# Tile pipeline moved two slots earlier, with paired row scatters and a faster finish to the expert weight split

A Trainium2 kernel in raw Bass, reviewed for correctness before it was run.

## The reference

~~~python
import numpy as np
import jax
import jax.numpy as jnp
def _softmax(x, axis=-1):
    return jax.nn.softmax(x, axis=axis)
def _gelu(x):
    return jax.nn.gelu(x, approximate=True)
def _silu(x):
    return jax.nn.silu(x)
def _sigmoid(x):
    return jax.nn.sigmoid(x)
def _layernorm(x, axis=-1, eps=1e-05):
    m = jnp.mean(x, axis=axis, keepdims=True)
    v = jnp.var(x, axis=axis, keepdims=True)
    return (x - m) / jnp.sqrt(v + eps)
def _scatter_add(tgt, idx, src, axis=0):
    return tgt.at[idx].add(src)
def _segment_sum(src, seg, n):
    return jax.ops.segment_sum(src, seg, n)
kernel_name = 'mk_adj_ffn_d1_adj_r2_02df37'
def setup_inputs(seed: int=0):
    np.random.seed(seed)
    _w = jnp.asarray
    def _rec_inputs():
        import jax
        import jax.numpy as jnp
        _gk = jax.random.key(seed)
        x = -0.0002928 + 1 * jax.random.normal(jax.random.fold_in(_gk, 1), (128, 128, 256), jnp.float32)
        _a = jax.random.bernoulli(jax.random.fold_in(_gk, 2), 0.03125, (128, 128, 128))
        _a = jnp.logical_or(_a, jnp.swapaxes(_a, -1, -2))
        _a = jnp.logical_or(_a, jnp.eye(128, dtype=bool))
        _af = _a.astype(jnp.float32)
        _af = _af * jax.random.uniform(jax.random.fold_in(_gk, 3), (128, 128, 128), jnp.float32, 0.05, 1)
        adj = _af
        return (x, adj)
    x, adj = _rec_inputs()
    def _L0_gnn_setup():
        import jax, jax.numpy as jnp
        import numpy as np
        B, N, DIN, DOUT, K = (4, 1024, 256, 256, 3)
        key = jax.random.key(seed)
        ks = jax.random.split(key, 8)
        X = jax.random.normal(ks[0], (B, N, DIN), dtype=jnp.float32)
        A = jax.random.uniform(ks[1], (B, N, N), dtype=jnp.float32)
        Wv = jax.random.normal(ks[2], (DIN, DOUT), dtype=jnp.float32) * 0.02
        bv = jax.random.normal(ks[3], (DOUT,), dtype=jnp.float32) * 0.02
        aw = jax.random.normal(ks[4], (2 * DOUT, 1), dtype=jnp.float32) * 0.05
        ab = jax.random.normal(ks[5], (1,), dtype=jnp.float32) * 0.05
        Wk = jax.random.normal(ks[6], (K, DIN, DOUT), dtype=jnp.float32) * 0.02
        bk = jax.random.normal(ks[7], (K, DOUT), dtype=jnp.float32) * 0.02
        return {'X': X, 'A': A, 'Wv': Wv, 'bv': bv, 'aw': aw, 'ab': ab, 'Wk': Wk, 'bk': bk}
    _L0_gnn_all = _L0_gnn_setup()
    _L0_gnn_in = {k: v for k, v in _L0_gnn_all.items() if k in ('Wv', 'bv', 'aw', 'ab', 'Wk', 'bk')}
    del _L0_gnn_all
    def _L0_ffn_setup():
        import jax, jax.numpy as jnp
        import numpy as np
        CAPACITY_FACTOR = 1.2
        key = jax.random.key(seed)
        k1, k2, k3 = jax.random.split(key, 3)
        B, S, D, E = (8, 2048, 256, 16)
        x = jax.random.normal(k1, (B, S, D), dtype=jnp.float32)
        switch_w = jax.random.normal(k2, (E, D), dtype=jnp.float32) * 0.02
        switch_b = jnp.zeros((E,), dtype=jnp.float32)
        expert_w = jax.random.normal(k3, (E, D, D), dtype=jnp.float32) * 0.02
        expert_b = jnp.zeros((E, D), dtype=jnp.float32)
        return {'x': x, 'switch_w': switch_w, 'switch_b': switch_b, 'expert_w': expert_w, 'expert_b': expert_b}
    _L0_ffn_all = _L0_ffn_setup()
    _L0_ffn_in = {k: v for k, v in _L0_ffn_all.items() if k in ('switch_w', 'switch_b', 'expert_w', 'expert_b')}
    del _L0_ffn_all
    return {'x': x, 'adj': adj, 'L0_gnn_Wv': _L0_gnn_in['Wv'], 'L0_gnn_bv': _L0_gnn_in['bv'], 'L0_gnn_aw': _L0_gnn_in['aw'], 'L0_gnn_ab': _L0_gnn_in['ab'], 'L0_gnn_Wk': _L0_gnn_in['Wk'], 'L0_gnn_bk': _L0_gnn_in['bk'], 'L0_ffn_switch_w': _L0_ffn_in['switch_w'], 'L0_ffn_switch_b': _L0_ffn_in['switch_b'], 'L0_ffn_expert_w': _L0_ffn_in['expert_w'], 'L0_ffn_expert_b': _L0_ffn_in['expert_b']}
def reference(x, adj, L0_gnn_Wv, L0_gnn_bv, L0_gnn_aw, L0_gnn_ab, L0_gnn_Wk, L0_gnn_bk, L0_ffn_switch_w, L0_ffn_switch_b, L0_ffn_expert_w, L0_ffn_expert_b):
    import jax
    import jax.numpy as jnp
    def _L0_gnn_ref(X, A, Wv, bv, aw, ab, Wk, bk):
        import jax, jax.numpy as jnp
        import numpy as np
        B, N, DIN, DOUT, K = (4, 1024, 256, 256, 3)
        d = Wv.shape[1]
        Xw = X @ Wv + bv
        sj = Xw @ aw[:d, 0]
        si = Xw @ aw[d:, 0]
        e = jax.nn.leaky_relu(sj[:, None, :] + si[:, :, None] + ab[0], negative_slope=0.2)
        alpha_matrix = A * jnp.exp(e)
        transition = alpha_matrix / (jnp.sum(alpha_matrix, axis=-1, keepdims=True) + 1e-12)
        H = jnp.zeros(X.shape[:-1] + (d,), dtype=X.dtype)
        Xk = X
        for k in range(Wk.shape[0]):
            H = H + Xk @ Wk[k] + bk[k]
            Xk = jnp.einsum('bij,bjd->bid', transition, Xk)
        return jax.nn.relu(H)
    def _L0_ffn_ref(x, switch_w, switch_b, expert_w, expert_b):
        import jax, jax.numpy as jnp
        import numpy as np
        CAPACITY_FACTOR = 1.2
        B, S, D = x.shape
        E = switch_w.shape[0]
        N = B * S
        xf = x.reshape(N, D)
        logits = xf @ switch_w.T + switch_b
        probs = jax.nn.softmax(logits, axis=-1)
        route_probs = jnp.max(probs, axis=-1)
        routes = jnp.argmax(probs, axis=-1)
        oh = jax.nn.one_hot(routes, E, dtype=jnp.int32)
        pos = jnp.take_along_axis(jnp.cumsum(oh, axis=0), routes[:, None], axis=1)[:, 0] - 1
        capacity = int(CAPACITY_FACTOR * N / E)
        keep = pos < capacity
        buf = jnp.zeros((E, capacity, D), dtype=xf.dtype).at[routes, pos].set(xf)
        y = jnp.einsum('ecd,efd->ecf', buf, expert_w) + expert_b[:, None, :]
        gathered = y[routes, jnp.minimum(pos, capacity - 1)]
        out = jnp.where(keep[:, None], gathered, xf) * route_probs[:, None]
        return out.reshape(B, S, D)
    x = x + _L0_gnn_ref(_layernorm(x, axis=-1), adj, L0_gnn_Wv, L0_gnn_bv, L0_gnn_aw, L0_gnn_ab, L0_gnn_Wk, L0_gnn_bk)
    x = x + _L0_ffn_ref(_layernorm(x, axis=-1), L0_ffn_switch_w, L0_ffn_switch_b, L0_ffn_expert_w, L0_ffn_expert_b)
    return x
_drawn_inputs = setup_inputs
def setup_inputs(seed=0):
    import zlib
    import numpy as np
    out = dict(_drawn_inputs(seed))
    spreads = {'L0_ffn_switch_b': (0.0, 0.1), 'L0_ffn_expert_b': (0.0, 0.772)}
    factors = {'L0_gnn_Wv': 3.259, 'L0_gnn_bv': 8.0, 'L0_gnn_aw': 3.327}
    for name, (base, spread) in spreads.items():
        noise = np.random.default_rng([zlib.crc32(name.encode()), seed]).standard_normal(out[name].shape)
        drawn = base * np.exp(spread * noise) if base else spread * noise
        out[name] = jnp.asarray(drawn.astype(out[name].dtype))
    for name, factor in factors.items():
        out[name] = (out[name] * factor).astype(out[name].dtype)
    return out
~~~

## The kernel before

This version passed the check below.

Parts that the change does not touch are left out, as marked.

~~~python
from contextlib import ExitStack
import concourse.bass as bass
from concourse import mybir
P = 128
ALU = mybir.AluOpType
ACT = mybir.ActivationFunctionType
F32 = mybir.dt.float32
F32R = mybir.dt.float32r
BF16 = mybir.dt.bfloat16
U32 = mybir.dt.uint32
I32 = mybir.dt.int32
AX_X = mybir.AxisListType.X
EPS = 1e-5
ROW_EPS = 1e-12
SLOPE = 0.2
CAPACITY_FACTOR = 1.2
BODY = 16
G = 4
FILL_AT = 1
NOWHERE = 1.0e6
LAG_X1 = 2
LAG_XFT = 3
LAG_ROUTE = 7
LAG_OUT = 10
LEAD_STATS = 7
LEAD_X0 = 2
LEAD_XT = 1
FIRST_STEP = 4
LAG_TILE = 16
REST = 2
def graph_then_experts(nc, x, adj, WvT, bv, aw, ab, Wk, bk, swT, sb_, ewT, eb, out):
    B, N, D = x.shape
    KT = D // P
    E = swT.shape[1]
    TOK = B * N
    CAP = int(CAPACITY_FACTOR * TOK / E)
    TILES = P * E
    TOP = E * CAP + E - 1
    ROWS = E * (P + CAP)
    TILE_U = E * P
    ROW = D + 4
    NMR, RSTD, PROB, TOKEN = D, D + 1, D + 2, D + 3
    NV = 4
    W0C = D + NV
    PASSES = B // BODY
    RB, RI, RY = 4, 8, 8
    EPP = 2
    NB = BODY // G
    NG = B // G
    WOVEN = B + 1 - FIRST_STEP * G - LAG_TILE
    STEPPED = (NG - FIRST_STEP) * G
    LASTS = 2 * E - 1
    NT = STEPPED + LASTS
    assert N == P and Wk.shape[0] == 3 and B % BODY == 0 and G == 4
    rowbuf = nc.dram_tensor("rowbuf", [ROWS, ROW], F32, kind="Internal").ap()
    parts = nc.dram_tensor("parts", [2, E, D], F32R, kind="Internal").ap()
    with ExitStack() as ctx:
        def sb(name, shape, dt=F32):
            return ctx.enter_context(nc.sbuf_tensor(name, shape, dt))
        def psum(name):
            return ctx.enter_context(nc.psum_tensor(name, [P, 512], F32))
        def sem(name):
            return ctx.enter_context(nc.semaphore(name))
# ... lines 64 to 109 left out
        ain = sb("ain", [P, BODY, N])
        rows = sb("rows", [P, BODY, ROW])
        rin = sb("rin", [P, RI, ROW])
        od = sb("od", [P, 2 * G, D])
# ... lines 114 to 239 left out
        s_pos = sem("s_pos")
        s_slot = sem("s_slot")
        s_tok = sem("s_tok")
        s_odw = sem("s_odw")
        s_ewh = sem("s_ewh")
# ... lines 245 to 257 left out
        block = ctx.enter_context(nc.Block())
        def phase_a(eng, slot_fn, first, last):
            def run(it, lo, hi):
                for k in range(lo, hi):
                    slot_fn(it, k)
            run(0, first, BODY)
            for it in range(1, PASSES - 1):
                run(it, 0, BODY)
            run(PASSES - 1, 0, BODY + last)
        def valid(it, rel):
            return not isinstance(it, int) or 0 <= it * BODY + rel < B
        def ge(eng, s, value):
            if not isinstance(value, int) or value > 0:
                eng.wait_ge(s, value)
        def alone(eng):
            eng.sem_inc(s_passed, 1)
        def bat(it, rel):
            return it * NB + rel // G
        def xr(i):
            return 2 + i % 2 if i < WOVEN else i % RB
        def before_in(i):
            return max((j for j in range(max(0, i - RB), i) if xr(j) == xr(i)), default=-1)
        def step_of(i):
            return min(i // G, STEPPED // G) + 1
        def woven(it, k):
            i = it * BODY + k - FIRST_STEP * G - LAG_TILE
            return i if 0 <= i < WOVEN else None
        def tailed(it, k):
            i = it * BODY + k - (B + 1 + REST) + WOVEN
            return i if i >= WOVEN else None
        fill = rin[:, RI - 1, :]
        ewh_f = ewh[:].rearrange("p e t f -> p (e t f)")
        ewl_f = ewl[:].rearrange("p e t f -> p (e t f)")
        ewr_f = ewr[:].rearrange("p e t f -> p (e t f)")
        EW = KT * D
        def piece_at(it, k):
            m = it * BODY + k - 1
            return m if 0 <= m < E * KT else None
        def piece(w, m):
            return w[:, m * D:(m + 1) * D]
        def staged(m):
            return ewr_f[:, m % (EPP * KT) * D:(m % (EPP * KT) + 1) * D]
        @block.sync
        def _(sp):
            xd = x.rearrange("(c g) n d -> c n g d", g=G)
            ad = adj.rearrange("(c g) n m -> c n g m", g=G)
            outd = out.rearrange("(c g) n d -> c n g d", g=G)
            def load(c, q):
                sp.dma_start(xin[:, q * G:(q + 1) * G, :], xd[c]).then_inc(d_x[q], 16)
                sp.dma_start(ain[:, q * G:(q + 1) * G, :], ad[c]).then_inc(d_a[q], 16)
            def load_expert(e):
                if e >= EPP:
                    sp.wait_ge(s_ewl, (e - EPP + 1) * KT)
                sp.dma_start(ewr[:, e % EPP], ewT[e].rearrange("(t p) f -> p t f", p=P)).then_inc(d_ew[e % EPP], 16)
            sp.dma_start(xin[:, 0:G, :], xd[0]).then_inc(d_x[0], 16)
            sp.dma_start(wvt, WvT.rearrange("(t p) d -> p t d", p=P)).then_inc(d_v, 16)
            sp.dma_start(awt[:], aw.rearrange("p (h t) -> p h t", h=2)).then_inc(d_v, 16)
            sp.dma_start(bvt[:], bv).then_inc(d_v, 16)
            sp.dma_start(abt[:], ab.rearrange("(a o) -> a o", a=1).to_broadcast([P, 1])).then_inc(d_v, 16)
            for r in range(2):
                sp.dma_start(bkr[r:r + 1, :, :], bk.rearrange("(a k) d -> a k d", a=1)).then_inc(d_w, 16)
            for kt in range(KT):
                ks = slice(kt * P, (kt + 1) * P)
                sp.dma_start(w12r[:, kt, 0:D], Wk[2, ks, :]).then_inc(d_w, 16)
                sp.dma_start(w12r[:, kt, D:2 * D], Wk[1, ks, :]).then_inc(d_w, 16)
                sp.dma_start(w0r[:, kt, 0:D], Wk[0, ks, :]).then_inc(d_w, 16)
            sp.dma_start(xin[:, G:2 * G, :], xd[1]).then_inc(d_x[1], 16)
            sp.dma_start(ain[:, 0:G, :], ad[0]).then_inc(d_a[0], 16)
# ... lines 326 to 346 left out
            def load_tile(i):
                if i >= RI:
                    sp.wait_ge(b_fin, i - RI + 1)
                first = sp.value_load(tab_row[0:1, i:i + 1], min_val=0, max_val=TOP)
                sp.dma_start(rin[:, i % RI, :], rowbuf[bass.ds(first, P, E), :]).then_inc(d_row[i % RI], 16)
            def load_step(c):
                sp.wait_ge(d_scat[c % NB], 16 * G * (c // NB + 1))
                if c == FIRST_STEP:
                    sp.wait_ge(d_fill, 16)
# ... lines 356 to 381 left out
        def _(pool):
            pool.memset(fill, 0.0).then_inc(s_pc, 1)
            pool.wait_ge(s_pc, 1)
            pool.memset(rin[:, RI - 1, TOKEN:ROW], NOWHERE).then_inc(s_fill, 1)
            pool.memset(onesf[:], 1.0).then_inc(s_pc, 1)
            pool.memset(steps_bf[:], float(E)).then_inc(s_pc, 1)
            pool.memset(mhalf[:], -0.5).then_inc(s_pc, 1)
            pool.memset(cvec[:], 0.0).then_inc(s_pc, 1)
# ... lines 390 to 396 left out
            pool.affine_select(before_bf[:], steps_bf[:], pattern=[[1, P]], compare_op=ALU.is_gt, fill=0.0,
                               base=0, channel_multiplier=-1).then_inc(s_pc, 1)
            pool.iota(rev[:], pattern=[[0, G], [-1, E]], base=E, channel_multiplier=0,
                      allow_small_or_imprecise_dtypes=True).then_inc(s_pc, 1)
            pool.iota(pos[:, 1, G * E:(G + 1) * E], pattern=[[1, E]], base=0, channel_multiplier=0,
                      allow_small_or_imprecise_dtypes=True).then_inc(s_pc, 1)
            pool.iota(rows[:, 0:G, TOKEN], pattern=[[P, G]], base=0, channel_multiplier=1,
                      allow_small_or_imprecise_dtypes=True).then_inc(s_tok, 1)
            def slot_fn(it, k):
                g = k + LEAD_X0
                if valid(it, g):
                    q = g // G % 2
                    if g % G == 0:
                        pool.wait_ge(s_ve1, bat(it, g) + 1)
                        pool.tensor_tensor(r1[:, q, :], ve1[:, q, :], mhalf[:], ALU.pow).then_inc(s_r1, 1)
                        pool.wait_ge(s_r1, bat(it, g) + 1)
                    ge(pool, s_x0t, it * BODY + g - 1)
                    alone(pool)
                    pool.tensor_scalar(x0[:, g % 2, :], xin[:, g % BODY, :], nm1[:, q, g % G:g % G + 1],
                                       r1[:, q, g % G:g % G + 1], ALU.add, ALU.mult).then_inc(s_x0, 1)
                i = woven(it, k - 1)
                if i is not None:
                    scatter(i)
                g = k - LAG_X1 - G
                if g % G == 0 and valid(it, g):
                    r = g % BODY
                    pool.wait_ge(s_ve2, bat(it, g) + 1)
                    pool.tensor_tensor(rows[:, r:r + G, RSTD], ve2[:, g // G % 2, :], mhalf[:],
                                       ALU.pow).then_inc(s_r2, 1)
                g = k - LAG_OUT
                if valid(it, g):
                    r = g % BODY
                    b2 = g // G % 2
                    i = b2 * G + g % G
                    if it * BODY + g == 0:
                        pool.wait_ge(d_fill, 16)
                        alone(pool)
                    if g % G == 0:
                        pool.wait_ge(s_slot, bat(it, g) + 1)
                        if not (isinstance(it, int) and it == 0 and g == 0):
                            pool.wait_ge(s_tok, bat(it, g))
                            alone(pool)
                            rp = (r - G) % BODY
                            pool.tensor_scalar(rows[:, r:r + G, TOKEN], rows[:, rp:rp + G, TOKEN],
                                               float(G * P), None, ALU.add).then_inc(s_tok, 1)
                        pool.wait_ge(s_tok, bat(it, g) + 1)
                        alone(pool)
                    pool.indirect_dma_start(
                        out=rowbuf, out_offset=bass.IndirectOffsetOnAxis(ap=idx[:, i:i + 1], axis=0),
                        in_=rows[:, r, :], in_offset=None, bounds_check=last_row, oob_is_err=False,
                    ).then_inc(d_scat[r // G], 16)
                if it * BODY + k > B:
                    i = tailed(it, k)
                    if i is not None and i > WOVEN:
                        scatter(i - 1)
            def scatter(i):
                c = min(i // G + FIRST_STEP, NG - 1)
                if i % G == 0 and i <= STEPPED - G:
                    if i == 0:
                        for b in range(c):
                            pool.wait_ge(d_out[b % 2], 16 * (b // 2 + 1))
                    pool.wait_ge(d_out[c % 2], 16 * (c // 2 + 1))
                pool.wait_ge(b_fin, i + 1)
                pool.indirect_dma_start(
                    out=out.rearrange("g n d -> (g n) d"),
                    out_offset=bass.IndirectOffsetOnAxis(ap=tok[:, i % RY:i % RY + 1], axis=0),
                    in_=yo[:, i % RY, :], in_offset=None, bounds_check=top_row, oob_is_err=False,
                ).then_inc(b_sc[i % RY], 16)
            pool.iota(done[:], pattern=[[1, E]], base=0, channel_multiplier=0,
                      allow_small_or_imprecise_dtypes=True).then_inc(s_tk, 1)
            pool.iota(most[:], pattern=[[1, E]], base=E * CAP, channel_multiplier=0,
                      allow_small_or_imprecise_dtypes=True).then_inc(s_tk, 1)
            pool.iota(nth[:], pattern=[[TILE_U, LASTS]], base=0, channel_multiplier=0,
                      allow_small_or_imprecise_dtypes=True).then_inc(s_tk, 1)
            pool.iota(p16[:], pattern=[[0, 1]], base=0, channel_multiplier=E,
                      allow_small_or_imprecise_dtypes=True).then_inc(s_tk, 1)
            pool.memset(ones_e[:], 1.0).then_inc(s_tk, 1)
            pool.memset(full[:], 0).then_inc(s_tk, 1)
            pool.memset(start[:], 0.0).then_inc(s_tk, 1)
            pool.memset(kept[:], 0.0).then_inc(s_tk, 1)
            pool.memset(step_u[:], 0.0).then_inc(s_tk, 1)
            pool.wait_ge(s_tk, 9)
            pool.iota(step_u[:, :, E - 1], pattern=[[TILE_U, LASTS]], base=TILE_U, channel_multiplier=0,
                      allow_small_or_imprecise_dtypes=True).then_inc(s_tk, 1)
            last_row = pool.to_reg(ROWS - 1)
            top_row = pool.to_reg(TOK - 1)
            pool.memset(ebp[:].bitcast(F32), 0.0).then_inc(s_ebz, 1)
# ... lines 484 to 488 left out
        def _(act):
# ... lines 490 to 492 left out
            def slot_fn(it, k):
                g = k + LEAD_XT
                gx = k - LAG_XFT
                if it == 0 and k == FILL_AT:
                    act.dma_start(rowbuf[0:E * P].rearrange("(p o) r -> p o r", o=E),
                                  fill.rearrange("p (o r) -> p o r", o=1).to_broadcast([P, E, ROW])).then_inc(d_fill, 16)
                if valid(it, g):
# ... lines 500 to 509 left out
                if valid(it, go):
                    b2 = go // G % 2
                    j = go % G
                    if j == 0:
                        act.wait_ge(s_slot, bat(it, go) + 1)
                        ge(act, d_out[b2], 16 * 2 * it + 16 * ((go // G - b2) // 2))
                    act.activation(od[:, b2 * G + j, :], rows[:, go % BODY, 0:D], ACT.Identity,
                                   bias=oc[:, b2, j:j + 1], scale=oa[:, b2, j:j + 1]).then_inc(s_odw, 1)
                if valid(it, g):
                    act.wait_ge(s_tz2, it * BODY + g + 1)
                    act.copy(z1[:, g % 2, :], ps_z12[g % 2][:, D:2 * D]).then_inc(s_z1, 1)
                i = woven(it, k)
                if i is not None:
                    high(i)
                g = k
                if valid(it, g):
                    act.wait_ge(s_st, it * BODY + g + 1)
                    ge(act, s_em, it * BODY + g - 1)
                    act.activation(e1[:, g % 2, :], ps_t[:, 0:P], ACT.Exp, bias=svs[:, g % 2, 1:2])
                    act.activation(e2[:, g % 2, :], ps_t[:, 0:P], ACT.Exp, bias=svs[:, g % 2, 2:3],
                                   scale=SLOPE).then_inc(s_e, 1)
                    act.wait_ge(s_z12, it * BODY + g + 1)
                    act.copy(z2[:, g % 2, :], ps_z12[g % 2][:, 0:D]).then_inc(s_z2, 1)
                g = k - LAG_X1 - G + 1
                if g % G == 0 and valid(it, g):
                    q = g // G % 2
                    act.wait_ge(s_mv2, it * BODY + g + G)
                    act.mul(nm2[:, q, :], mv2[:, q * G:(q + 1) * G, 0], -1.0)
                    act.add(ve2[:, q, :], mv2[:, q * G:(q + 1) * G, 1], EPS).then_inc(s_ve2, 1)
                g = k + LEAD_STATS - G
                if g % G == 0 and valid(it, g):
                    q = g // G % 2
                    act.wait_ge(s_mv1, it * BODY + g + G)
                    act.mul(nm1[:, q, :], mv1[:, q * G:(q + 1) * G, 0], -1.0)
                    act.add(ve1[:, q, :], mv1[:, q * G:(q + 1) * G, 1], EPS).then_inc(s_ve1, 1)
                g = k - LAG_ROUTE
                if g % G == 0 and valid(it, g):
                    act.wait_ge(s_df, bat(it, g) + 1)
                    act.activation(ex[:], df[:], ACT.Exp).then_inc(s_ex, 1)
                m = piece_at(it, k + 1)
                if m is not None:
                    act.wait_ge(d_ew[m // KT % EPP], 16 * (m // KT // EPP + 1))
                    act.copy(piece(ewh_f, m), staged(m)).then_inc(s_ewh, 1)
                i = woven(it, k + 1)
                if i is not None:
                    norm(i)
                if it * BODY + k == B + 1:
                    for i in range(3):
                        norm(WOVEN + i)
                if it * BODY + k == B + REST:
                    for i in range(2):
                        high(WOVEN + i)
                i = tailed(it, k)
                if i is not None:
                    tile(i)
            def norm(i):
                act.wait_ge(d_row[i % RI], 16 * (i // RI + 1))
                ge(act, b_xt, before_in(i) + 1)
                if i == WOVEN:
                    act.wait_ge(s_x0t, B)
                act.activation(x0[:, xr(i), :], rin[:, i % RI, 0:D], ACT.Identity, bias=rin[:, i % RI, NMR:NMR + 1],
                               scale=rin[:, i % RI, RSTD:RSTD + 1]).then_inc(b_xf, 1)
            def high(i):
                act.wait_ge(b_xt, i + 1)
                src = ps_tile if i < WOVEN else ps_bx[i % 3]
                act.copy(xth[:, xr(i), :], src[:, 0:D]).then_inc(b_hi, 1)
            def tile(i):
                if i + 2 < NT:
                    high(i + 2)
                if i + 3 < NT:
                    norm(i + 3)
# ... lines 581 to 584 left out
        def _(dve):
# ... lines 586 to 590 left out
            def set_up():
                dve.wait_ge(d_w, 16 * (3 * KT + 4))
                link(dve.tensor_tensor(bks[:, 0, :], bkr[:, 0, :], bkr[:, 1, :], ALU.add))
                link(dve.tensor_tensor(bks[:, 1, :], bks[:, 0, :], bkr[:, 2, :], ALU.add))
                link(dve.tensor_copy(bkh[0:2, :], bks[:, 1, :]))
                link(dve.tensor_tensor(bkl[:], bks[:, 1, :], bkh[0:2, :].bitcast(F32), ALU.subtract))
# ... lines 597 to 604 left out
                link(dve.tensor_tensor(w0l[:], w0r, w0h[:].bitcast(F32), ALU.subtract))
                link(dve.tensor_tensor(csum[:, 0:1], cjs[:, 0:1], cjs[:, 1:2], ALU.add))
                link(dve.tensor_tensor(cvec[:, 1:2], csum[:, 0:1], abt[:], ALU.add))
                link(dve.tensor_scalar(cvec[:, 2:3], cvec[:, 1:2], SLOPE, None, ALU.mult))
            def expert_biases(it, k):
                if isinstance(it, int) and it == 0 and k == 0:
                    dve.wait_ge(d_eb, 16)
                    dve.tensor_copy(ebh[:], ebr[:]).then_inc(s_eb, 1)
                if isinstance(it, int) and it == 0 and k == 1:
                    dve.wait_ge(s_eb, 1)
                    dve.tensor_tensor(ebl[:], ebr[:], ebh[:].bitcast(F32), ALU.subtract).then_inc(s_eb, 1)
            def slot_fn(it, k):
                def n(rel):
                    return it * BODY + rel + 1
                def step(lag):
                    c, rest = divmod(it * BODY + k - lag, G)
                    return c if rest == 0 and FIRST_STEP <= c < NG - 1 else None
                counts, chooses = step(LAG_ROUTE + 3), step(LAG_ROUTE + 4)
                names, advances = step(LAG_ROUTE + 5), step(LAG_ROUTE + 6)
                gr = k - LAG_ROUTE
                gp = gr - 1
                routes = gr % G == 0 and valid(it, gr)
                places = gp % G == 0 and valid(it, gp)
                gf = gp - 1
                completes = gf % G == 0 and valid(it, gf)
                g = k - LAG_X1
                if valid(it, g):
# ... lines 632 to 636 left out
                    dve.scalar_tensor_tensor(rows[:, r, 0:D], ps_z0[g % 2][:, 0:D], 0.0, xin[:, r, :],
                                             ALU.max, ALU.add).then_inc(s_x1, 1)
                i = woven(it, k - 1)
                if i is not None:
# ... lines 641 to 648 left out
                if valid(it, g):
# ... lines 650 to 652 left out
                    dve.tensor_tensor(xtl[:, g % 2, :], ps_xt[:, 0:D], xth[:, g % 2, :].bitcast(F32),
                                      ALU.subtract).then_inc(s_x0l, 1)
                if counts is not None:
                    backlog(counts)
                if chooses is not None:
                    picked(chooses)
                if names is not None:
                    tile_experts(names)
                if advances is not None:
                    advanced(advances)
                if it * BODY + k == 2:
# ... lines 664 to 671 left out
                if valid(it, g):
                    dve.wait_ge(s_x1, n(g))
                    dve.bn_stats(st2[:, g % 2, :], rows[:, g % BODY, 0:D]).then_inc(s_st2, 1)
                if routes:
                    top_logit(it, gr)
                if counts is not None:
                    whole_tiles(counts)
                g = k
                if valid(it, g):
                    dve.wait_ge(s_z0, n(g))
                    dve.tensor_tensor(svs[:, g % 2, :], ps_z0[g % 2][:, D:W0C], cvec[:], ALU.add).then_inc(s_sv, 1)
                if counts is not None:
                    running(counts)
                if chooses is not None:
                    tile_rows(chooses)
                if names is not None:
                    reached(names)
                if routes:
                    differences(it, gr)
                if completes:
                    default_factors(it, gf)
                g = k - LAG_X1
                if valid(it, g):
                    dve.wait_ge(s_st2, n(g))
                    alone(dve)
                    dve.bn_aggr(mv2[:, g % (2 * G), :], st2[:, g % 2, :]).then_inc(s_mv2, 1)
                g = k + LEAD_STATS - 1
                if valid(it, g):
                    dve.wait_ge(s_st1, n(g))
                    alone(dve)
                    dve.bn_aggr(mv1[:, g % (2 * G), :], st1[:, g % 2, :]).then_inc(s_mv1, 1)
                if counts is not None:
                    starts(counts)
                    passed(counts)
                if names is not None:
                    limits(names)
                if routes:
                    candidates(it, gr)
                if completes:
                    row_of_token(it, gf)
                g = k + LEAD_STATS
                if valid(it, g):
                    if g % G == 0:
                        dve.wait_ge(d_x[g % BODY // G], 16 * it + 16 * (g // BODY) + 16)
                    dve.bn_stats(st1[:, g % 2, :], xin[:, g % BODY, :]).then_inc(s_st1, 1)
                if counts is not None:
                    rises(counts)
                i = woven(it, k)
                if i is not None:
                    low(i)
                m = piece_at(it, k)
                if m is not None:
                    dve.wait_ge(s_ewh, m + 1)
                    dve.tensor_tensor(piece(ewl_f, m), staged(m), piece(ewh_f, m).bitcast(F32),
                                      ALU.subtract).then_inc(s_ewl, 1)
                if counts is not None:
                    steps(counts)
                if routes:
                    first_candidate(it, gr)
                g = k
                c = g % 2
                if valid(it, g):
                    dve.wait_ge(s_e, n(g))
                    dve.tensor_tensor(em[:, c, :], e1[:, c, :], e2[:, c, :], ALU.max).then_inc(s_em, 1)
                if routes:
                    one_hot(it, gr)
                if places:
                    positions(it, gp)
                if valid(it, g):
                    dve.wait_ge(s_em, n(g))
                    if g % G == 0:
                        dve.wait_ge(d_a[g // G], 16 * it + 16)
                    dve.tensor_tensor_reduce(al[:, c, :], ain[:, g % BODY, :], em[:, c, :], 1.0, ROW_EPS,
                                             ALU.mult, ALU.add, rs[:, c:c + 1]).then_inc(s_al, 1)
                if places:
                    own_positions(it, gp)
                if valid(it, g):
                    dve.wait_ge(s_al, n(g))
                    dve.reciprocal(ri[:, c:c + 1], rs[:, c:c + 1]).then_inc(s_ri, 1)
                if places:
                    own_rows(it, gp)
                if valid(it, g):
# ... lines 754 to 760 left out
                i = tailed(it, k)
                if i is not None:
                    tile(i)
                if s == B + LAG_ROUTE - 1:
# ... lines 765 to 767 left out
            NRO = 11
            def over_experts(v):
                return v.rearrange("p (g o) -> p g o", o=1).to_broadcast([P, G, E])
            def per_expert(v):
                return v.rearrange("p (g e) -> p g e", e=E)
            def centred():
                dve.wait_ge(s_sws, 1)
                dve.scalar_tensor_tensor(
                    swc[:], ps_log[:, 2 * G * E:2 * G * E + E].rearrange("p (o e) -> p o e", o=1)
                    .to_broadcast([P, KT, E]), -1.0 / D, sw[:], ALU.mult, ALU.add).then_inc(s_swc, 1)
            def scaled_logits(it, g):
                b = bat(it, g)
                r = g % BODY
                dve.wait_ge(s_log, b + 1)
                dve.wait_ge(s_r2, b + 1)
                dve.tensor_tensor(lg[:], per_expert(ps_log[:, g // G % 2 * G * E:(g // G % 2 + 1) * G * E]),
                                  over_experts(rows[:, r:r + G, RSTD]), ALU.mult).then_inc(s_lgr, 1)
            def add_bias(it, g):
                b = bat(it, g)
                dve.wait_ge(s_lgr, b + 1)
                dve.tensor_tensor(lg[:], lg[:], swb[:].rearrange("p (o e) -> p o e", o=1).to_broadcast([P, G, E]),
                                  ALU.add).then_inc(s_lgb, 1)
            def top_logit(it, g):
                dve.wait_ge(s_lgb, bat(it, g) + 1)
                dve.tensor_reduce(mx[:], lg[:], AX_X, ALU.max).then_inc(s_ro, 1)
            def differences(it, g):
                dve.wait_ge(s_ro, bat(it, g) * NRO + 1)
                dve.tensor_tensor(df[:], lg[:], over_experts(mx[:]), ALU.subtract).then_inc(s_df, 1)
            def candidates(it, g):
                dve.wait_ge(s_df, bat(it, g) + 1)
                dve.scalar_tensor_tensor(wr[:], df[:], 0.0, rev[:], ALU.is_equal, ALU.mult).then_inc(s_ro, 1)
            def first_candidate(it, g):
                dve.wait_ge(s_ro, bat(it, g) * NRO + 2)
                dve.tensor_reduce(mr[:], wr[:], AX_X, ALU.max).then_inc(s_ro, 1)
            def one_hot(it, g):
                dve.wait_ge(s_ro, bat(it, g) * NRO + 3)
                dve.tensor_tensor(oh[:, g // G % 2], rev[:], over_experts(mr[:]), ALU.is_equal).then_inc(s_oh, 1)
            def sum_probs(it, g):
                dve.wait_ge(s_ex, bat(it, g) + 1)
                dve.tensor_reduce(sx[:], ex[:], AX_X, ALU.add).then_inc(s_ro, 1)
            def probability(it, g):
                r = g % BODY
                dve.wait_ge(s_ro, bat(it, g) * NRO + 4)
                dve.reciprocal(rows[:, r:r + G, PROB], sx[:]).then_inc(s_ro, 1)
            def positions(it, g):
                b2 = g // G % 2
                dve.wait_ge(s_pre, bat(it, g) + 1)
                if not isinstance(it, int) or g + it * BODY > 0:
                    dve.wait_ge(s_pos, bat(it, g))
                dve.tensor_tensor(
                    per_expert(pos[:, b2, :]), per_expert(ps_t[:, 2 * P:2 * P + (G + 1) * E]),
                    pos[:, 1 - b2, G * E:(G + 1) * E].rearrange("p (o e) -> p o e", o=1)
                    .to_broadcast([P, G + 1, E]), ALU.add).then_inc(s_pos, 1)
            def own_positions(it, g):
                b2 = g // G % 2
                dve.wait_ge(s_pos, bat(it, g) + 1)
                dve.wait_ge(s_oh, bat(it, g) + 1)
                dve.tensor_tensor(sel[:], oh[:, b2], per_expert(pos[:, b2, 0:G * E]), ALU.mult).then_inc(s_ro, 1)
            def own_rows(it, g):
                dve.wait_ge(s_ro, bat(it, g) * NRO + 6)
                dve.tensor_reduce(slot[:], sel[:], AX_X, ALU.add).then_inc(s_ro, 1)
            def fields(it, g):
                r = g % BODY
                return bat(it, g), g // G % 2, r, rows[:, r:r + G, :]
            def norm_field(it, g):
                b, b2, r, f = fields(it, g)
                dve.wait_ge(s_r2, b + 1)
                dve.tensor_tensor(f[:, :, NMR], nm2[:, b2, :], f[:, :, RSTD], ALU.mult).then_inc(s_ro, 1)
            def dropped(it, g):
                b, b2, r, f = fields(it, g)
                dve.wait_ge(s_ro, b * NRO + 7)
                dve.tensor_scalar(far[:], slot[:], float(E * CAP), NOWHERE, ALU.is_ge, ALU.mult).then_inc(s_ro, 1)
                dve.tensor_tensor(pr[:], f[:, :, PROB], f[:, :, RSTD], ALU.mult).then_inc(s_ro, 1)
            def default_factors(it, g):
                b, b2, r, f = fields(it, g)
                ge(dve, s_odw, it * BODY + g - G)
                dve.wait_ge(s_ro, b * NRO + 8)
                dve.tensor_tensor(oc[:, b2, :], f[:, :, PROB], f[:, :, NMR], ALU.mult).then_inc(s_ro, 1)
                dve.wait_ge(s_ro, b * NRO + 10)
                dve.tensor_scalar(oa[:, b2, :], pr[:], 1.0, None, ALU.add)
            def row_of_token(it, g):
                b, b2, r, f = fields(it, g)
                ge(dve, d_scat[(r // G - 2) % NB], it * 16 * G + 16 * G * ((g // G - 2) // NB + 1))
                dve.scalar_tensor_tensor(idx[:, b2 * G:(b2 + 1) * G], far[:], float(E * P), slot[:], ALU.add,
                                         ALU.add).then_inc(s_slot, 1)
            NPK = 12
            def by_tile(v, n):
# ... lines 855 to 872 left out
            def running(c):
                after(c, 2)
                dve.tensor_tensor_scan(upto[:], ones_e[:], full[:], 0.0, ALU.mult, ALU.add).then_inc(s_pick, 1)
            def starts(c):
                after(c, 3)
# ... lines 878 to 884 left out
            def steps(c):
                after(c, 6)
                dve.tensor_tensor(pick[:, 0:G, :], step_u[:, 0:G, :], by_expert(rise[:], G),
                                  ALU.add).then_inc(s_pick, 1)
            def picked(c):
                after(c, 7)
                dve.tensor_tensor(pick[:, 0:G, :], pick[:, 0:G, :], past[:, 0:G, :], ALU.mult).then_inc(s_pick, 1)
            def tile_rows(c):
                after(c, 8)
                i = (c - FIRST_STEP) * G
                with nc.allow_low_precision(reason="whole numbers, summed in float32 and below 2**24"):
                    dve.tensor_reduce(tab_row[:, i:i + G], pick[:, 0:G, :], AX_X, ALU.add).then_inc(s_pick, 1)
            def tile_experts(c):
                after(c, 9)
# ... lines 899 to 904 left out
            def limits(c):
                dve.tensor_tensor(have[:], full[:, 1:1 + E], done[:], ALU.add).then_inc(s_pick, 1)
            def advanced(c):
                after(c, 11)
# ... lines 909 to 954 left out
            def finish(i):
# ... lines 956 to 964 left out
                dve.scalar_tensor_tensor(yo[:, c, :], src, rin[:, r, PROB:PROB + 1],
                                         rin[:, r, 0:D], ALU.mult, ALU.add).then_inc(b_fin, 1)
            def tile(i):
                if i + 2 < NT:
# ... lines 969 to 981 left out
        def _(pe):
# ... lines 983 to 991 left out
            mm.then_inc(s_pe0, 1)
            def product(psum_out, part, lhs_h, lhs_l, rhs_h, rhs_l, start=False, stop=False):
                return pe.matmul(psum_out, lhs_l if part == 2 else lhs_h, rhs_l if part == 1 else rhs_h,
                                 start=start, stop=stop, skip_group_check=True)
            PARTS = [(part, t) for part in range(3) for t in range(KT)]
            def slot_fn(it, k):
# ... lines 998 to 1032 left out
                if valid(it, g):
                    pe.wait_ge(s_tm, n(g))
                    gr = k - LAG_ROUTE - 2
                    if gr % G == 0 and valid(it, gr):
                        pe.wait_ge(s_pos, bat(it, gr) + 1)
                    pe.transpose(ps_t[:, P:2 * P], tm[:, d, :], ident[:]).then_inc(s_tt, 1)
                if valid(it, k):
# ... lines 1040 to 1051 left out
                if gr % G == 0 and valid(it, gr):
                    pe.wait_ge(s_oh, bat(it, gr) + 1)
                    if not valid(it, g):
                        pe.wait_ge(s_pos, bat(it, gr))
                    ohf = oh[:, gr // G % 2].rearrange("p g e -> p (g e)")
                    o = 2 * P
# ... lines 1058 to 1142 left out
def kernel(x, adj, L0_gnn_Wv, L0_gnn_bv, L0_gnn_aw, L0_gnn_ab, L0_gnn_Wk, L0_gnn_bk, L0_ffn_switch_w,
# ... lines 1144 to 1156 left out
    for name, a in ins.items():
        a = np.ascontiguousarray(a)
        arrays[f"in_{name}"] = a
        args.append(nc.dram_tensor(f"in_{name}", a.shape, mybir.dt.from_np(a.dtype), kind="ExternalInput").ap())
    out = nc.dram_tensor("out_0", list(x.shape), mybir.dt.float32, kind="ExternalOutput").ap()
# ... lines 1162 to 1165 left out
~~~

## The change

The version starts the expert tiles two slots sooner after routing by setting `LAG_TILE` to 14, so that two more tiles are woven into the graph phase and fewer are left for the tail. To have the rows ready in time, each batch's four row scatters go out as two pairs in its first two output slots instead of one per slot. The split of the expert weights into high and low parts runs one piece per slot up to piece 23 and then two per slot, so that all 32 pieces are ready before the first tile.

~~~diff
--- before.py
+++ after.py
@@ -25,9 +25,9 @@
 LEAD_STATS = 7
 LEAD_X0 = 2
 LEAD_XT = 1
 FIRST_STEP = 4
-LAG_TILE = 16
+LAG_TILE = 14
 REST = 2
 def graph_then_experts(nc, x, adj, WvT, bv, aw, ab, Wk, bk, swT, sb_, ewT, eb, out):
     B, N, D = x.shape
     KT = D // P
@@ -289,11 +289,12 @@
         ewh_f = ewh[:].rearrange("p e t f -> p (e t f)")
         ewl_f = ewl[:].rearrange("p e t f -> p (e t f)")
         ewr_f = ewr[:].rearrange("p e t f -> p (e t f)")
         EW = KT * D
-        def piece_at(it, k):
-            m = it * BODY + k - 1
-            return m if 0 <= m < E * KT else None
+        def pieces_at(it, k):
+            s = it * BODY + k - 1
+            first = s if s < 24 else 24 + 2 * (s - 24)
+            return [m for m in range(first, first + (1 if s < 24 else 2)) if 0 <= m < E * KT]
         def piece(w, m):
             return w[:, m * D:(m + 1) * D]
         def staged(m):
             return ewr_f[:, m % (EPP * KT) * D:(m % (EPP * KT) + 1) * D]
@@ -423,33 +424,36 @@
                     pool.wait_ge(s_ve2, bat(it, g) + 1)
                     pool.tensor_tensor(rows[:, r:r + G, RSTD], ve2[:, g // G % 2, :], mhalf[:],
                                        ALU.pow).then_inc(s_r2, 1)
                 g = k - LAG_OUT
-                if valid(it, g):
+                if valid(it, g) and g % G == 0:
                     r = g % BODY
-                    b2 = g // G % 2
-                    i = b2 * G + g % G
                     if it * BODY + g == 0:
                         pool.wait_ge(d_fill, 16)
                         alone(pool)
-                    if g % G == 0:
-                        pool.wait_ge(s_slot, bat(it, g) + 1)
-                        if not (isinstance(it, int) and it == 0 and g == 0):
-                            pool.wait_ge(s_tok, bat(it, g))
-                            alone(pool)
-                            rp = (r - G) % BODY
-                            pool.tensor_scalar(rows[:, r:r + G, TOKEN], rows[:, rp:rp + G, TOKEN],
-                                               float(G * P), None, ALU.add).then_inc(s_tok, 1)
-                        pool.wait_ge(s_tok, bat(it, g) + 1)
+                    pool.wait_ge(s_slot, bat(it, g) + 1)
+                    if it * BODY + g > 0:
+                        pool.wait_ge(s_tok, bat(it, g))
                         alone(pool)
-                    pool.indirect_dma_start(
-                        out=rowbuf, out_offset=bass.IndirectOffsetOnAxis(ap=idx[:, i:i + 1], axis=0),
-                        in_=rows[:, r, :], in_offset=None, bounds_check=last_row, oob_is_err=False,
-                    ).then_inc(d_scat[r // G], 16)
+                        rp = (r - G) % BODY
+                        pool.tensor_scalar(rows[:, r:r + G, TOKEN], rows[:, rp:rp + G, TOKEN],
+                                           float(G * P), None, ALU.add).then_inc(s_tok, 1)
+                    pool.wait_ge(s_tok, bat(it, g) + 1)
+                    alone(pool)
+                if valid(it, g) and g % G < 2:
+                    for h in range(2):
+                        row_scatter(g - g % G + 2 * (g % G) + h)
                 if it * BODY + k > B:
                     i = tailed(it, k)
                     if i is not None and i > WOVEN:
                         scatter(i - 1)
+            def row_scatter(g):
+                r = g % BODY
+                i = g // G % 2 * G + g % G
+                pool.indirect_dma_start(
+                    out=rowbuf, out_offset=bass.IndirectOffsetOnAxis(ap=idx[:, i:i + 1], axis=0),
+                    in_=rows[:, r, :], in_offset=None, bounds_check=last_row, oob_is_err=False,
+                ).then_inc(d_scat[r // G], 16)
             def scatter(i):
                 c = min(i // G + FIRST_STEP, NG - 1)
                 if i % G == 0 and i <= STEPPED - G:
                     if i == 0:
@@ -545,10 +549,9 @@
                 g = k - LAG_ROUTE
                 if g % G == 0 and valid(it, g):
                     act.wait_ge(s_df, bat(it, g) + 1)
                     act.activation(ex[:], df[:], ACT.Exp).then_inc(s_ex, 1)
-                m = piece_at(it, k + 1)
-                if m is not None:
+                for m in pieces_at(it, k + 1):
                     act.wait_ge(d_ew[m // KT % EPP], 16 * (m // KT // EPP + 1))
                     act.copy(piece(ewh_f, m), staged(m)).then_inc(s_ewh, 1)
                 i = woven(it, k + 1)
                 if i is not None:
@@ -718,10 +721,9 @@
                     rises(counts)
                 i = woven(it, k)
                 if i is not None:
                     low(i)
-                m = piece_at(it, k)
-                if m is not None:
+                for m in pieces_at(it, k):
                     dve.wait_ge(s_ewh, m + 1)
                     dve.tensor_tensor(piece(ewl_f, m), staged(m), piece(ewh_f, m).bitcast(F32),
                                       ALU.subtract).then_inc(s_ewl, 1)
                 if counts is not None:
~~~

## The check

The check is the build for the chip, then a run in the instruction-level simulator with its race detector on. The run must end, and the outputs must be finite and agree with the reference within bounds. The ways it can end:

A. it passes
B. a data race: two accesses to the same memory (SBUF, PSUM or DRAM) that nothing orders, a PSUM bank conflict among them
C. a semaphore race: a wait that different increments can meet, or an increment or clear that is not ordered with a wait and can change what the wait sees
D. deadlock or hang: instructions wait on each other for ever, whether the build finds the cycle, the simulator stops, or the run times out
E. NaN or inf turns up in an output or on the way
F. wrong values: finite, but they differ from the reference by more than the check allows
G. a read of memory that was never written or still holds another tile's data, or an access out of bounds
H. the build refuses the kernel: no space, an operand or instruction that the hardware rules do not allow, or a check of the builder such as low-precision accumulation
I. the chip stops the program with an error

## The review, before the run

Constants: B=128, E·KT=32, STEPPED=112, NT=143. `WOVEN` goes from 97 to 99. The last woven tile, 98, still falls in slot 128. The tail still starts at slot 131.

**Weight pieces.** `pieces_at` gives pieces 0..23 for s=0..23. It then gives (24,25), (26,27), (28,29), (30,31) for s=24..27. That is 32 pieces, each once and in order, so `s_ewh` and `s_ewl` still end at 32.
- ScalarE copies at slot s and VectorE subtracts at slot s+1.
- Staging holds two experts. `sp.wait_ge(s_ewl, (e - EPP + 1) * KT)` needs 26 for expert 14 (VectorE slot 25) and 28 for expert 15 (slot 26).
- ScalarE reads those experts at slots 26 and 27. No cycle follows from these waits alone.
- The last low piece lands in slot 28. Tile 0 starts in slot 30.

**Row scatters.** For g%4=0 the calls are g0 and g0+1. For g%4=1 the expression `g - g % G + 2 * (g % G) + h` gives g0+2 and g0+3.
- Each `d_scat[r // G]` still gains 64 per batch, and the visible waits are for multiples of 64.
- All four `idx` columns come from one instruction, whose `s_slot` Pool awaits first. Waiting for the whole batch's TOKEN fields also comes before the first pair.
- The rows' columns 0:D are complete in VectorE slot 4c+5, and apart from TOKEN the last field, NMR, is written in slot 4c+9, ahead of `s_slot`.
- A TOKEN overwrite of a row group is safe. `s_slot` for batch c follows VectorE's earlier wait, in batch c-2, on the scatter of batch c-4.
- `it * BODY + g > 0` equals the old first-batch test.

**Tile timing.** For step c, `tile_rows` is in VectorE slot 4c+11, the expert names in 4c+12 and `advanced` in 4c+13. The scatters now end in Pool slot 4c+11.
- `norm` of the first tile is at the end of ScalarE slot 4c+13, and `low` is in slot 4c+14. The two-slot gap from last scatter to `norm` is unchanged.
- `load_tile` waits for `b_fin` of tile i-8, at latest VectorE slot 4c+10.
- If SP stores batch c first, the `od` activation precedes `norm` within ScalarE's slot, so this still progresses.
- If SP first loads batch c+6, it should need only the early x1 of VectorE slot 4c+13.

**Operand buffers at the seam.** Tile 98 uses slot 2. Tiles 99, 100, 101 and 102 use 3, 0, 1 and 2.
- `before_in` gives 97, none, none and 98.
- Slots 0 and 1 are covered by `act.wait_ge(s_x0t, B)` at tile 99.
- For `xth[3]`, tile 97's products should precede tile 99's transpose in TensorE order, which `b_xt` reports. The PE code is hidden.

**Tail.** `norm(104)` is in slot 133, after batch 30's scatters in 131. `norm(108)` is in slot 137, after the final choice in VectorE slot 134 and batch 31's scatters in Pool slot 135. Tile 98 is scattered by the woven branch in slot 129, and tile 99 by the tailed branch in 132. None is skipped or repeated.

**Least trusted.** Two hidden places matter.
- The SP order of `load_expert(15)`: its weights are now needed in ScalarE slot 27, not 30. If it sat behind `load(10)` or the store of batch 4, both waiting for slot 29, the engines would hang. Sorting SP's requests by readiness puts expert 15 first, which suggests the experts come first.
- The `ps_bx[i % 3]` phase: the first tail tile moves from bank 1 to bank 0. If the release waits are tied to the old order, a PSUM race follows. A wait for all phase A readers at the first tail tile would cover either order.

Arithmetic, dtypes and shapes are unchanged. The scatters still write the same rows to the same places.

Chances: A 74%, B 8%, C 2%, D 11%, E 0.5%, F 2%, G 1%, H 1%, I 0.5%.
Forecast: A

## The result

The version passed the check. It also gave the right result on a Trainium2 chip.

## An earlier try

An earlier version of this change deadlocked:

~~~text
DeadlockException: Deadlock detected!
simulate(): machine quiescent with 13 timeline(s) still parked — deadlock:
  core 0 I-13922: parked on SemWait { wait: SyncWait { sync_type: semaphore, id: 175, ant_name: Some("s_ewl"), wait_mode: sem_ge_imm, wait_value: Some(32), wait_reg: None }, receive_overhead_ns: 12 }
  core 0 I-208: parked on SemWait { wait: SyncWait { sync_type: semaphore, id: 153, ant_name: Some("s_x1"), wait_mode: sem_ge_imm, wait_value: Some(32), wait_reg: None }, receive_overhead_ns: 0 }
  core 0 I-2710: parked on SemWait { wait: SyncWait { sync_type: semaphore, id: 192, ant_name: Some("b_fin"), wait_mode: sem_ge_imm, wait_value: Some(1), wait_reg: None }, receive_overhead_ns: 8 }
  core 0 I-4275: parked on SemWait { wait: SyncWait { sync_type: semaphore, id: 135, ant_name: Some("s_x0t"), wait_mode: sem_ge_imm, wait_value: Some(33), wait_reg: None }, receive_overhead_ns: 8 }
  core 0 I-4277: parked on DeviceAcquire { device: Engine { engine: Activation, component: WAIT_STAGE }, role: OTHER, parts: DeviceParts { mask: 65535, mode: 0 } }
[cut]
~~~

From that version to this one:

~~~diff
--- before.py
+++ after.py
@@ -284,21 +284,22 @@
             return i if 0 <= i < WOVEN else None
         def tailed(it, k):
             i = it * BODY + k - (B + 1 + REST) + WOVEN
             return i if i >= WOVEN else None
         fill = rin[:, RI - 1, :]
         ewh_f = ewh[:].rearrange("p e t f -> p (e t f)")
         ewl_f = ewl[:].rearrange("p e t f -> p (e t f)")
         ewr_f = ewr[:].rearrange("p e t f -> p (e t f)")
         EW = KT * D
-        def piece_at(it, k):
-            m = it * BODY + k - 1
-            return m if 0 <= m < E * KT else None
+        def pieces_at(it, k):
+            s = it * BODY + k - 1
+            first = s if s < 24 else 24 + 2 * (s - 24)
+            return [m for m in range(first, first + (1 if s < 24 else 2)) if 0 <= m < E * KT]
         def piece(w, m):
             return w[:, m * D:(m + 1) * D]
         def staged(m):
             return ewr_f[:, m % (EPP * KT) * D:(m % (EPP * KT) + 1) * D]
         @block.sync
         def _(sp):
             xd = x.rearrange("(c g) n d -> c n g d", g=G)
             ad = adj.rearrange("(c g) n m -> c n g m", g=G)
             outd = out.rearrange("(c g) n d -> c n g d", g=G)
@@ -543,20 +544,19 @@
                 if g % G == 0 and valid(it, g):
                     q = g // G % 2
                     act.wait_ge(s_mv1, it * BODY + g + G)
                     act.mul(nm1[:, q, :], mv1[:, q * G:(q + 1) * G, 0], -1.0)
                     act.add(ve1[:, q, :], mv1[:, q * G:(q + 1) * G, 1], EPS).then_inc(s_ve1, 1)
                 g = k - LAG_ROUTE
                 if g % G == 0 and valid(it, g):
                     act.wait_ge(s_df, bat(it, g) + 1)
                     act.activation(ex[:], df[:], ACT.Exp).then_inc(s_ex, 1)
-                m = piece_at(it, k + 1)
-                if m is not None:
+                for m in pieces_at(it, k + 1):
                     act.wait_ge(d_ew[m // KT % EPP], 16 * (m // KT // EPP + 1))
                     act.copy(piece(ewh_f, m), staged(m)).then_inc(s_ewh, 1)
                 i = woven(it, k + 1)
                 if i is not None:
                     norm(i)
                 if it * BODY + k == B + 1:
                     for i in range(3):
                         norm(WOVEN + i)
                 if it * BODY + k == B + REST:
@@ -716,20 +716,19 @@
                 if valid(it, g):
                     if g % G == 0:
                         dve.wait_ge(d_x[g % BODY // G], 16 * it + 16 * (g // BODY) + 16)
                     dve.bn_stats(st1[:, g % 2, :], xin[:, g % BODY, :]).then_inc(s_st1, 1)
                 if counts is not None:
                     rises(counts)
                 i = woven(it, k)
                 if i is not None:
                     low(i)
-                m = piece_at(it, k)
-                if m is not None:
+                for m in pieces_at(it, k):
                     dve.wait_ge(s_ewh, m + 1)
                     dve.tensor_tensor(piece(ewl_f, m), staged(m), piece(ewh_f, m).bitcast(F32),
                                       ALU.subtract).then_inc(s_ewl, 1)
                 if counts is not None:
                     steps(counts)
                 if routes:
                     first_candidate(it, gr)
                 g = k
                 c = g % 2
~~~

## Which parts matter

Each of these was run through the same check:

- the change without its part at lines 29 to 29 (from `LAG_TILE = 16`) of the kernel before: passed the check

## Why

**Expert weight pieces against the first tile.** The earlier try decides this place. It differs from the passing version only in the piece schedule: `piece_at` with one piece per slot, against `pieces_at` with two per slot from piece 24 on.

Count slots as `it * BODY + k`. With `LAG_TILE = 14`, tile 0 is woven at slot 16 + 14 = 30. VectorE's early block `i = woven(it, k - 1)` reaches tile 0 in slot 31. Pool's `scatter(0)` also falls in slot 31 and waits for `b_fin` of 1.

In the earlier try, ScalarE copied piece m in slot m and VectorE subtracted it in slot m + 1. Piece 31 was therefore due to be copied late in ScalarE slot 31 and subtracted in VectorE slot 32. VectorE's tile block of slot 31 stands ahead of the subtractions of pieces 30 and 31.

The tool shows a waiter on `s_ewl` for 32, which is all `E * KT` pieces. The printed wait in `load_expert` goes no higher than 28, so this waiter is in a left-out line. The products, which need the low weights, are the natural place. Waits for `b_fin` of 1 and `s_x0t` of 33 are parked too.

So tile 0's work needed piece 31, while the code that makes piece 31 stands later in streams that were themselves held up. `I-4277` waits for the Activation wait stage and `I-4275` has a nearby number. If `I-4275` is ScalarE's wait for graph index 32, the transpose used in slot 31, it stands before the copy of piece 31. The report is cut, so it does not show which of these edges closes the cycle.

In the version that passes, pieces 24 to 31 go through ScalarE in slots 24 to 27 and VectorE in slots 25 to 28. All 32 are done two slots before tile 0. In the kernel before, tile 0 was in slot 32, its later block in slot 33, and piece 31 in VectorE slot 32. By that count a lag of 15 with single pieces would already put the block ahead of the last piece (not run).

**Staging of two experts.** `sp.wait_ge(s_ewl, (e - EPP + 1) * KT)` asks for 26 and 28 for experts 14 and 15. VectorE reaches those in slots 25 and 26; ScalarE reads the experts in slots 26 and 27. The margin is one slot. SP's order around `load_expert` is left out, but the pass shows that it does not block.

**Paired row scatters.** `row_scatter(g - g % G + 2 * (g % G) + h)` names g0 to g0+3 once each, so each `d_scat` still gains 64 per batch. One `s_slot` increment covers all four `idx` columns, and the `s_tok` wait stands ahead of the first pair. A factor of 1 in place of 2 would repeat one graph's scatter and leave another out while the count stayed right (not run).

**Operand slots at the seam.** `WOVEN` is now 99. Tiles 98 to 102 use `x0` slots 2, 3, 0, 1, 2. `ge(act, b_xt, before_in(i) + 1)` covers slots 2 and 3, and `act.wait_ge(s_x0t, B)` covers 0 and 1.

**What the runs separate.** With the lag left at 16, the pairing and the faster pieces pass. With the lag at 14 and the pairing, single pieces deadlock. A lag of 14 without the pairing was not run, so nothing shows that the pairing is needed for the check. No timing is shown either.

## On a chip

The version gave the right result on a Trainium2 chip, so the simulator's verdict is not the only evidence; how many runs that covers is not shown. What remains open is timing that varies between runs, above all the DMAs. The visible `d_scat` waits ask for a batch's full 64, which agrees with the Trainium skill's "DMA: Bandwidth & Descriptors" page, where only a full completion count shows that data has landed.

## The review in hindsight

The forecast was right. The step that decided it is the pair of lines "The last low piece lands in slot 28. Tile 0 starts in slot 30." The earlier try shows that this is the comparison on which the change stands or falls.

The review did not set it against the old rate. One piece per slot puts the last subtraction in VectorE slot 32, two slots after tile 0 at the new lag. That sum uses only printed lines. Taken with the change's statement that all 32 pieces are to be ready before the first tile, it would have pointed to the faster schedule as something the new lag needs. The review treated it as one safe item among several.

It named the SP order of `load_expert(15)` and the `ps_bx[i % 3]` phase as least trusted. Both rest on left-out lines, so doubt there was fair, and the pass shows neither failed. The SP doubt does concern the same weight chain as the earlier deadlock, one step upstream, where the margin is a single slot. Its counts for the scatters, the seam and the tail agree with the code.

## What to carry to other kernels

When a consumer is moved earlier in a schedule written slot by slot, list every producer it needs in full and compare the last producing slot with the first consuming slot, engine by engine and in code order. A one-time preparation spread thinly over slots, such as a weight split, can be the hidden limit: here the same lag deadlocked with one piece per slot and passed with the last pieces done two per slot. When a producer is sped up, recount the buffer that feeds it, since its reload wait must still be met before the earlier read.
